# A change to a kernel

A Trainium2 kernel in raw Bass. Each change is traced through the code before it is run; then its result is given, and at the end why.

## The inputs

From the reference program:

~~~python
kernel_name = 'mk_seq_postln_d1_jaxref_r4_981e43'
~~~

The reference program's inputs, by name, type and shape:

~~~text
L0_attn_x: float32 [32, 512, 256]
L0_attn_W_attn: float32 [256, 512]
L0_attn_b_attn: float32 [512]
L0_attn_W_k2: float32 [256, 256]
L0_attn_b_k2: float32 [256]
L0_attn_W_proj: float32 [256, 256]
L0_attn_b_proj: float32 [256]
L0_ffn_router_indices: int32 [512, 2]
L0_ffn_routing_weights: float32 [512, 8]
L0_ffn_gate_up_proj: float32 [8, 256, 512]
L0_ffn_gate_up_proj_bias: float32 [8, 512]
L0_ffn_down_proj: float32 [8, 256, 256]
L0_ffn_down_proj_bias: float32 [8, 256]
~~~

## The kernel

This version passes the check below. Parts that the changes do not touch are left out, as marked.

~~~python
from contextlib import ExitStack
import numpy as np
# ... lines 3 to 8 stand in the diff
ACT = mybir.ActivationFunctionType
P = 128
HEADS, HEAD_DIM = 16, 16
GROUP = 4
GROUPS = HEADS // GROUP
# ... lines 14 to 34 stand in the diff
          (4, 9): ("k2", 0, 4), (5, 9): ("k2", 1, 5)}
N_PIECES = len(PIECES)
RING, KEY_DEPTH, MAX_DEPTH, JUNK = 6, 2, 3, 2
FFN_SLOTS = (3, 4, 5, 7, 8, 9)
def piece_ending(place, slot, ahead, batches):
    if (place, slot) not in PIECES:
        return None
# ... lines 42 to 53 stand in the diff
    assert (tokens, width) == (512, 256) and routed == tokens and inter == width and batches > 1
    end = UNITS * batches
    n_rows = experts * inter2 // P
    last = blocks - 1
    ctx = ExitStack()
    with ctx:
        def sb(name, shape, dt=F32):
            return ctx.enter_context(nc.sbuf_tensor(name, shape, dt))
        def ps(name, cols):
            return ctx.enter_context(nc.psum_tensor(name, [P, cols], F32))
        def sem(name):
            return ctx.enter_context(nc.semaphore(name))
        ident = sb("ident", [P, P])
        wq = sb("wq", [P, halves, 2 * halves, P])
        wk2 = sb("wk2", [P, halves, halves, P])
# ... lines 69 to 97 stand in the diff
        den = sb("den", [P, blocks, GROUP])
        rden = sb("rden", [P, blocks, GROUP])
        stats = sb("stats", [P, blocks, 6])
# ... lines 101 to 103 left out
        rstd = sb("rstd", [P, 5, blocks])
        shift = sb("shift", [P, blocks])
        x1_routed = sb("x1_routed", [P, blocks, width])
        score_t = [ps(f"score_t{i}", 512) for i in range(KEY_DEPTH)]
        score = [ps(f"score{i}", 512) for i in range(MAX_DEPTH)]
        out_t = ps("out_t", 512)
# ... lines 110 to 169 stand in the diff
        EXPERTS_FROM, PER_EXPERT = 10, 6
        n_steps = EXPERTS_FROM + PER_EXPERT * (experts + 1)
        step_times = [SLOTS * u + s for u in range(ffn_first, end) for s in FFN_SLOTS]
# ... lines 173 to 190 left out
        def unit_parts(unit):
            return unit // UNITS, unit % UNITS // GROUPS, unit % GROUPS
# ... lines 193 to 219 left out
        def take_stats(e, m, t, src):
            if t == 0 and m:
                e.wait_ge(s_aggr, m)
            e.bn_stats(stats[:, t, :], src[:, t, :]).then_inc(s_stats, 1)
        def aggregate(e, m):
            e.wait_ge(s_stats, blocks * (m + 1))
            if m:
                e.wait_ge(s_ln, 7 * m)
            for t in range(blocks):
                done = e.bn_aggr(mean_var[:, t, :], stats[:, t, :])
            done.then_inc(s_aggr, 1)
# ... lines 231 to 252 stand in the diff
                b = ahead + 1
                if (place, slot) == (5, 2) and 0 <= b < batches:
                    if b == 0:
                        e.wait_ge(s_const, 2)
                    else:
# ... lines 258 to 266 stand in the diff
                        e.wait_ge(s_apply, blocks)
# ... lines 268 to 294 stand in the diff
                    e.dma_start(out[b].rearrange("(t p) c -> p t c", p=P), resid[:, :, :]).then_inc(s_out, 16)
                if step_at.get(time) == LOADS:
                    e.wait_ge(s_key, SLOTS * last_batch)
                    e.dma_start(chosen_i, router_indices.rearrange("(t p) k -> p t k", p=P)).then_inc(s_fin, 16)
                    e.dma_start(route, routing_weights.rearrange("(t p) k -> p t k", p=P)).then_inc(s_fin, 16)
                    e.dma_start(down_b[0:experts, :], b_down).then_inc(s_fin, 16)
                    e.dma_start(up_b_rows[0:n_rows, :], b_up.rearrange("x (r p) -> (x r) p", p=P)).then_inc(s_fin, 16)
# ... lines 302 to 321 left out
        def _(e):
# ... lines 323 to 337 left out
            for time in times:
                unit, slot = divmod(time, SLOTS)
                place, ahead = unit % UNITS, unit // UNITS
                if 0 <= unit < end and slot % 2:
# ... lines 342 to 344 left out
                    e.wait_ge(s_exp, time + 1)
                    e.affine_select(out=view, in_=view, compare_op=ALU.is_ge, fill=0.0, base=-unit_parts(unit)[1],
                                    pattern=[[0, runs], [0, cut], [1, P]], channel_multiplier=-1).then_inc(s_mask, 1)
                if (place, slot) == (1, 5) and 0 <= ahead - 1 < batches:
                    wide = bass.AP(bias2[:, :].tensor, bias2[:, :].offset, [list(bias2[:, :].ap[0]), [0, blocks], [1, width]])
                    if ahead == 1:
# ... lines 351 to 366 stand in the diff
                    chans = slice(g * GROUP * HEAD_DIM, (g + 1) * GROUP * HEAD_DIM)
                    y = y_sum[b % 2][:, :, chans].rearrange("p t (h d) -> p t h d", d=HEAD_DIM)
                    e.wait_ge(s_normal, done + 1)
                    if a:
                        if g == 0:
                            e.wait_ge(s_value2, GROUPS * (b + 1))
                        e.tensor_tensor(y, y, y_second[g % 2][:, :, :, :], ALU.add).then_inc(s_added, 1)
# ... lines 374 to 399 left out
        def _(e):
            e.preload_act_table_set("natural_log_exp_and_others")
            for time in times:
                unit, slot = divmod(time, SLOTS)
                place, ahead = unit % UNITS, unit // UNITS
                if 0 <= unit < end:
                    pair = time // 2
# ... lines 407 to 414 stand in the diff
                for a, b in ((0, ahead + 1), (1, ahead)):
                    if (place, slot) == ((7, 0), (3, 0))[a] and 0 <= b < batches:
# ... lines 417 to 423 stand in the diff
                    kind, hf, b, n = piece
# ... lines 425 to 461 stand in the diff
                        guess_rstd(e, first_norm(b) + second)
                for second, at in ((0, ((4, 8), (5, 0), (5, 2), (5, 4))), (1, ((6, 8), (7, 0), (7, 2), (7, 4)))):
                    if (place, slot) in at and second <= b < batches:
# ... lines 465 to 490 left out
                if made and made[2] == 1:
                    n = halves * made[0] + made[1]
                    e.wait_ge(s_fsig, n + 1)
                    e.activation(sigm[n % 2], sigm[n % 2], ACT.Ln).then_inc(s_finv, 1)
                    e.wait_ge(s_finv, 2 * n + 1)
                    e.activation(sigm[n % 2], sigm[n % 2], ACT.Exp, scale=-1.0).then_inc(s_finv, 1)
            guess_rstd(e, NORMS - 1)
            for t in range(blocks):
                apply_norm(e, NORMS - 1, t, result, ffn)
# ... lines 500 to 507 stand in the diff
                for h in range(GROUP):
                    n, col = BANK_OF[h, kb]
                    pair = (SLOTS * unit + n) // 2
                    at = n % 2 * 512 + col + first - P * kb
                    if h == 0 or BANK_OF[h, kb][0] // 2 != BANK_OF[h - 1, kb][0] // 2:
                        e.wait_ge(s_mask, pair + 1)
                    done = e.matmul(out_t[32 * h:32 * h + 32, first:first + count], value[:, kb, GROUP * g + h, :],
                                    prob[pair % RING][:, at:at + count], start=start, stop=stop, skip_group_check=True)
                done.then_inc(s_pv, 1)
# ... lines 517 to 553 stand in the diff
                        e.wait_ge(s_value2, GROUPS * b + g + 1)
                    elif g == 0:
                        e.wait_ge(s_value1, b + 1)
                    if unit:
                        e.wait_ge(s_heads, unit)
# ... lines 559 to 564 left out
                    if slot == 2:
                        weigh(unit - 1, 2, 2 * P, 2 * P, stop=True)
                if slot == 5 and 0 <= unit - 1 < end:
# ... lines 568 to 577 stand in the diff
                for c in range(halves):
                    piece = piece_ending(place, slot + 1 - c, ahead, batches)
# ... lines 580 to 589 stand in the diff
                                e.wait_ge(s_attended, 2 * ahead)
# ... lines 591 to 619 stand in the diff
                    for hf in range(halves):
# ... lines 621 to 627 stand in the diff
                                done = e.transpose(misc[:, t * P:(t + 1) * P], y_sum[b % 2][:, t, hf * P:(hf + 1) * P], ident[:, :])
                            done.then_inc(s_yt_pe, 1)
                    for pair in range(2):
                        for j in range(2):
                            if (place, slot) == (2 + pair, 3 + j):
# ... lines 633 to 639 stand in the diff
                                    done = e.matmul(misc[:, j * width:(j + 1) * width], y_t[:, c, t * P:(t + 1) * P], wp[:, c, :],
                                                    start=(c == 0), stop=(c == halves - 1))
                                if j:
                                    done.then_inc(s_proj, 1)
# ... lines 644 to 689 left out
                if made:
# ... lines 691 to 696 left out
                    if (ex, pair) != (0, 0):
                        e.wait_ge(s_facc, 2 * (2 * ex + pair))
                    for j in range(2):
                        t = 2 * pair + j
                        for c in range(halves):
                            done = e.matmul(banks[DOWN][:, j * width:(j + 1) * width], inner[ex % 2][:, c, t * P:(t + 1) * P],
                                            down_w[ex % 2][:, c, :], start=(c == 0), stop=(c == halves - 1))
# ... lines 704 to 728 stand in the diff
                if 0 <= unit + LEAD < end:
                    b, a, g = unit_parts(unit + LEAD)
                    number = time + SLOTS * LEAD
                    for i, (h, qb, col) in enumerate(MAX_BANKS[slot]):
                        head, n = GROUP * g + h, P * (qb + 1)
                        mask = mask_first[:, :] if a and qb == 0 else mask_rows[a][:, tokens - n:tokens]
                        count = MAX_BEFORE[SLOTS] * (unit + LEAD) + MAX_BEFORE[slot] + i
                        if i == 0:
                            e.wait_ge(s_qry, number + 1)
# ... lines 738 to 769 stand in the diff
                    sums = heads[:, :, :, HEAD_DIM]
                    chans = slice(g * GROUP * HEAD_DIM, (g + 1) * GROUP * HEAD_DIM)
                    y = y_sum[b % 2][:, :, chans].rearrange("p t (h d) -> p t h d", d=HEAD_DIM)
                    wide = bass.AP(rden[:, :, :].tensor, rden[:, :, :].offset,
                                   [list(rden[:, :, :].ap[0]), [GROUP, blocks], [1, GROUP], [0, HEAD_DIM]])
                    e.wait_ge(s_turned, unit)
                    if a:
                        e.tensor_scalar(den[:, :, :], sums, 1e-30, None, ALU.max).then_inc(s_den, 1)
# ... lines 778 to 860 left out
                if made and made[2] == 1:
# ... lines 862 to 865 left out
                        e.wait_ge(s_fdn, 2 * (ex - 1))
                    e.tensor_tensor(inner[ex % 2][:, fb, :], lift[n % 2], sigm[n % 2], ALU.mult).then_inc(s_finner, 1)
            e.wait_ge(s_facc, 4 * experts)
# ... lines 869 to 884 stand in the diff
    args.append(nc.dram_tensor("layer_out", shape, F32, kind="ExternalOutput").ap())
    build_layer(nc, *args)
    result = run_bass_kernel_spmd(nc, [arrays], core_ids=[0])
    return result.results[0]["layer_out"]
~~~

## The check

Each version is built for the chip and then run in the instruction-level simulator with its race detector on. The run must end, and the outputs must be finite and agree with the reference within bounds. A version can fail by a data race, a semaphore race, a deadlock, NaN or inf, wrong values, a read of memory that it has not written, or a refusal by the build. The simulator fills memory that was never written with NaN and refuses most reads of bytes that still belong to an earlier tile.

## Change 1, to the kernel above

~~~diff
--- before.py
+++ after.py
@@ -3,6 +3,7 @@
 import concourse.bass as bass
 from concourse import mybir
 F32 = mybir.dt.float32
+F32R = mybir.dt.float32r
 BF16 = mybir.dt.bfloat16
 I32 = mybir.dt.int32
 ALU = mybir.AluOpType
@@ -14,21 +15,22 @@
 UNITS = 2 * GROUPS
 SLOTS = 10
 LEAD = 5
-PARTS_Q = (0, 0, 1, 0, 2, 1)
-PARTS_K = (0, 1, 0, 2, 0, 1)
+HIGH, LOW = 0, 1
+PARTS_Q = (HIGH, HIGH, LOW)
+PARTS_K = (HIGH, LOW, HIGH)
 TERMS = len(PARTS_Q)
 SCORE_ROWS = TERMS * HEAD_DIM
-MAX_PARTS = 3
+MAX_PARTS = 2
+SIDES, SIDE = 2, 64
 MASKED = -1e30
 LN_EPS = 1e-5
 HUGE = 3e38
-TWO_ONES = np.array([0x3F803F80], np.uint32).view(np.float32).item()
 SWIGLU_ALPHA, LIMIT = 1.702, 7.0
 KEY_BANKS = [[(h, 0, 0)] for h in range(4)] + [[(h, 3, 0), (h, 1, 128)] for h in range(4)] + [
-    [(0, 2, 0), (1, 2, 256)], [(2, 2, 0), (3, 2, 256)]]
+    [(0, 2, 0), (2, 2, 256)], [(1, 2, 0), (3, 2, 256)]]
 BANK_OF = {(h, kb): (n, col) for n, parts in enumerate(KEY_BANKS) for h, kb, col in parts}
-MAX_BANKS = [[(h, 3, 0)] for h in range(4)] + [[(h, 2, 0), (h, 0, 384)] for h in range(4)] + [
-    [(0, 1, 0), (1, 1, 256)], [(2, 1, 0), (3, 1, 256)]]
+MAX_BANKS = [[(h, 3, 0)] for h in (1, 0, 3, 2)] + [[(h, 2, 0), (h, 0, 384)] for h in (1, 0, 3, 2)] + [
+    [(1, 1, 0), (3, 1, 256)], [(0, 1, 0), (2, 1, 256)]]
 MAX_BEFORE = [sum(len(b) for b in MAX_BANKS[:n]) for n in range(SLOTS + 1)]
 TRIANGLES = [(512, 2, 1), (512, 2, 1), (512, 2, 2), (512, 2, 2), (256, 4, 1)]
 PIECES = {(7, 9): ("k", 0, 0), (0, 9): ("q", 0, 1), (1, 9): ("k", 1, 2), (2, 9): ("q", 1, 3),
@@ -42,12 +44,13 @@
     kind, hf, turn = PIECES[place, slot]
     b = ahead + (2 if place == UNITS - 1 else 1)
     return (kind, hf, b, N_PIECES * b + turn) if 0 <= b < batches else None
-def build_layer(nc, x, w_attn, b_attn, w_k2, b_k2, w_proj, b_proj,
+def build_layer(nc, x, x_turned, w_attn, b_qk, w_k2, w_proj, b_proj,
                 router_indices, routing_weights, w_up, b_up, w_down, b_down, out):
     batches, tokens, width = x.shape
     blocks = tokens // P
     halves = width // P
-    heads_half = HEADS // halves
+    pairs = HEADS // SIDES
+    pairs_half = pairs // halves
     experts, _, inter2 = w_up.shape
     inter = inter2 // 2
     routed = router_indices.shape[0]
@@ -69,29 +72,29 @@
         wp = sb("wp", [P, halves, width])
         bias_qk = sb("bias_qk", [P, 3 * halves])
         bias2 = sb("bias2", [P, width])
-        stack_q = [sb(f"stack_q{i}", [P, HEADS, tokens], BF16) for i in range(2)]
-        stack_k = [sb(f"stack_k{i}", [P, HEADS, tokens], BF16) for i in range(2)]
-        stack_k2 = [sb(f"stack_k2{i}", [P, HEADS, tokens], BF16) for i in range(2)]
+        stacks_at = nc.sbuf_base
+        stack_q = [sb(f"stack_q{i}", [P, pairs, tokens], F32R) for i in range(2)]
+        stack_k = [sb(f"stack_k{i}", [P, pairs, tokens], F32R) for i in range(2)]
+        stack_k2 = [sb(f"stack_k2{i}", [P, pairs, tokens], F32R) for i in range(2)]
+        prob_at = nc.sbuf_base
         prob = [sb(f"prob{i}", [P, 1024]) for i in range(RING)]
+        ones = nc.alloc_sbuf_tensor_at("ones", [2 * MAX_PARTS, pairs, tokens], F32R, offset=prob_at)
         value1 = sb("value1", [P, blocks, HEADS, 32])
         value2 = sb("value2", [P, blocks, HEADS, 32])
-        x_in = [sb(f"x_in{i}", [P, blocks, width]) for i in range(2)]
+        x_in = sb("x_in", [P, blocks, width])
         x_next = sb("x_next", [P, blocks, width])
         resid = sb("resid", [P, blocks, width])
         y_sum = [sb(f"y_sum{i}", [P, blocks, width]) for i in range(2)]
         y_second = [sb(f"y_second{i}", [P, blocks, GROUP, HEAD_DIM]) for i in range(2)]
         y_t = sb("y_t", [P, halves, tokens])
-        x_t = sb("x_t", [P, halves, tokens])
+        x_t = [sb(f"x_t{i}", [P, halves, tokens]) for i in range(2)]
         heads_t = sb("heads_t", [P, tokens])
-        part_h = [sb(f"part_h{i}", [P, tokens], BF16) for i in range(2)]
-        part_m = [sb(f"part_m{i}", [P, tokens], BF16) for i in range(2)]
-        part_l = [sb(f"part_l{i}", [P, tokens], BF16) for i in range(2)]
-        part_r = [sb(f"part_r{i}", [P, tokens]) for i in range(2)]
-        max_cols = [sb(f"max_cols{i}", [P, 2, HEADS, blocks]) for i in range(2)]
-        neg_h = sb("neg_h", [64, P], BF16)
-        neg_m = sb("neg_m", [64, P], BF16)
-        neg_l = sb("neg_l", [64, P], BF16)
-        neg_r = sb("neg_r", [64, P])
+        part_f = [sb(f"part_f{i}", [P, tokens]) for i in range(2)]
+        part_h = [sb(f"part_h{i}", [P, tokens], F32R) for i in range(2)]
+        part_l = [sb(f"part_l{i}", [P, tokens], F32R) for i in range(2)]
+        max_cols = [sb(f"max_cols{i}", [P, 2, SIDES, pairs, blocks]) for i in range(2)]
+        neg_h = sb("neg_h", [64, P], F32R)
+        neg_l = sb("neg_l", [64, P], F32R)
         mask_rows = [sb(f"mask_rows{i}", [P, tokens], BF16) for i in range(2)]
         mask_first = sb("mask_first", [P, P], BF16)
         junk = [sb(f"junk{i}", [P, tokens], BF16) for i in range(JUNK)]
@@ -110,60 +113,54 @@
         misc = ps("misc", 512)
         turn = ps("turn", 512)
         s_weights, s_rows, s_next, s_resid, s_out = (sem(f"s_{n}") for n in ("weights", "rows", "next", "resid", "out"))
-        s_x = [sem(f"s_x{i}") for i in range(2)]
+        s_x, s_xt = sem("s_x"), [sem(f"s_xt{i}") for i in range(2)]
         s_stack = {(kind, hf): sem(f"s_stack_{kind}{hf}") for kind in ("q", "k", "k2") for hf in range(halves)}
         s_maxrow = [sem(f"s_maxrow{i}") for i in range(2)]
-        s_const, s_ones, s_sorted, s_bias_t, s_bias = (sem(f"s_{n}") for n in ("const", "ones", "sorted", "bias_t", "bias"))
-        s_key, s_qry, s_pv, s_turned, s_xt_pe, s_piece, s_yt_pe, s_proj, s_neg_pe = (
-            sem(f"s_{n}") for n in ("key", "qry", "pv", "turned", "xt_pe", "piece", "yt_pe", "proj", "neg_pe"))
-        s_exp, s_heads, s_xt, s_high, s_mid, s_yt, s_negh, s_negm, s_rstd, s_apply = (
-            sem(f"s_{n}") for n in ("exp", "heads", "xt", "high", "mid", "yt", "negh", "negm", "rstd", "apply"))
-        s_max, s_rest, s_negr, s_value1, s_den, s_rden, s_normal, s_attended, s_stats, s_aggr = (
-            sem(f"s_{n}") for n in ("max", "rest", "negr", "value1", "den", "rden", "normal", "attended", "stats", "aggr"))
-        s_mask, s_low, s_negl, s_value2, s_added, s_biased, s_ln = (
-            sem(f"s_{n}") for n in ("mask", "low", "negl", "value2", "added", "biased", "ln"))
+        s_const, s_ones, s_bias = (sem(f"s_{n}") for n in ("const", "ones", "bias"))
+        s_key, s_qry, s_pv, s_turned, s_piece, s_yt_pe, s_proj, s_neg_pe = (
+            sem(f"s_{n}") for n in ("key", "qry", "pv", "turned", "piece", "yt_pe", "proj", "neg_pe"))
+        s_exp, s_heads, s_full, s_yt, s_negh, s_rstd, s_apply = (
+            sem(f"s_{n}") for n in ("exp", "heads", "full", "yt", "negh", "rstd", "apply"))
+        s_max, s_negl, s_value1, s_den, s_rden, s_normal, s_attended, s_stats, s_aggr = (
+            sem(f"s_{n}") for n in ("max", "negl", "value1", "den", "rden", "normal", "attended", "stats", "aggr"))
+        s_mask, s_split, s_value2, s_added, s_biased, s_ln = (
+            sem(f"s_{n}") for n in ("mask", "split", "value2", "added", "biased", "ln"))
         s_fin, s_fbias = sem("s_fin"), sem("s_fbias")
         s_fup = [sem(f"s_fup{i}") for i in range(2)]
         s_fdown = [sem(f"s_fdown{i}") for i in range(2)]
         s_fturn, s_fcopy, s_coef, s_fadd, s_fgu, s_fgate, s_flift, s_fexp, s_fsig, s_finv, s_fglu, s_finner, s_fdn, s_facc = (
             sem(f"s_{n}") for n in ("fturn", "fcopy", "coef", "fadd", "fgu", "fgate", "flift", "fexp", "fsig", "finv",
                                     "fglu", "finner", "fdn", "facc"))
-        raw_attn = prob[0][:, :].rearrange("p (h n) -> p h n", h=halves)
-        raw_k2 = prob[1][:, 0:halves * width].rearrange("p (h n) -> p h n", h=halves)
-        raw_bias = prob[2][:, 0:width]
-        bias_rows = prob[3][0:3 * halves, 0:P]
-        bias_sorted = prob[3][0:3 * halves, P:2 * P]
-        WEIGHTS = 6 * 16
+        WEIGHTS = 5 * 16
         spare = batches % 2
         last_batch = UNITS * (batches - 1)
         ffn_first = last_batch + UNITS - LEAD
         banks = [score[i][:, :] for i in range(MAX_DEPTH)]
         GATE, UP, DOWN = range(3)
-        def in_stack(stack, first, shape):
-            n = int(np.prod(shape))
-            flat = stack[spare][:, :, :].rearrange("p h t -> p (h t)")[:, 2 * first:2 * (first + n)].bitcast(F32)
-            names = "abcd"[:len(shape)]
-            sizes = dict(zip(names, shape))
-            return flat.rearrange(f"p ({' '.join(names)}) -> p {' '.join(names)}", **sizes)
+        def over_stack(name, stack, first, shape, dt=F32):
+            at = stacks_at + (2 * stack + spare) * pairs * tokens * 4 + 4 * first
+            return nc.alloc_sbuf_tensor_at(name, [P, *shape], dt, offset=at)[:, :] if len(shape) == 1 else \
+                nc.alloc_sbuf_tensor_at(name, [P, *shape], dt, offset=at)[:, :, :]
+        Q, K, K2 = range(3)
         weight_cols = halves * (inter2 + width)
-        up_w = [in_stack(stack_k, i * weight_cols, (halves, inter2)) for i in range(2)]
-        down_w = [in_stack(stack_k, i * weight_cols + halves * inter2, (halves, width)) for i in range(2)]
-        x1_t = in_stack(stack_k, 2 * weight_cols, (halves, tokens))
-        gate = [in_stack(stack_q, (0 + i) * tokens, (tokens,)) for i in range(2)]
-        sigm = [in_stack(stack_q, (2 + i) * tokens, (tokens,)) for i in range(2)]
-        lift = [in_stack(stack_q, (4 + i) * tokens, (tokens,)) for i in range(2)]
-        ffn = in_stack(stack_q, 6 * tokens, (blocks, width))
-        inner = [in_stack(stack_k2, 2048 + halves * tokens * i, (halves, tokens)) for i in range(2)]
-        down_b = in_stack(stack_k2, 0, (width,))
-        up_b = in_stack(stack_k2, 256, (experts * inter2 // P,))
-        chosen = in_stack(stack_k2, 512, (blocks, 2))
-        same = in_stack(stack_k2, 528, (blocks, 2))
-        route = in_stack(stack_k2, 544, (blocks, experts))
-        coef = in_stack(stack_k2, 576, (blocks, experts))
-        coef_t = in_stack(stack_k2, 1024, (tokens,))
-        up_b_rows = in_stack(stack_k2, 1536, (P,))
-        chosen_i = in_stack(stack_k2, 1664, (blocks, 2)).bitcast(I32)
-        up_b_odd = in_stack(stack_k2, 1792, (n_rows,))
+        up_w = [over_stack(f"up_w{i}", K, i * weight_cols, (halves, inter2)) for i in range(2)]
+        down_w = [over_stack(f"down_w{i}", K, i * weight_cols + halves * inter2, (halves, width)) for i in range(2)]
+        x1_t = over_stack("x1_t", K, 2 * weight_cols, (halves, tokens))
+        gate = [over_stack(f"gate{i}", Q, (0 + i) * tokens, (tokens,)) for i in range(2)]
+        sigm = [over_stack(f"sigm{i}", Q, (2 + i) * tokens, (tokens,)) for i in range(2)]
+        lift = [over_stack(f"lift{i}", Q, (4 + i) * tokens, (tokens,)) for i in range(2)]
+        ffn = over_stack("ffn", Q, 6 * tokens, (blocks, width))
+        inner = [over_stack(f"inner{i}", K2, 2048 + halves * tokens * i, (halves, tokens)) for i in range(2)]
+        down_b = over_stack("down_b", K2, 0, (width,))
+        up_b = over_stack("up_b", K2, 256, (experts * inter2 // P,))
+        chosen = over_stack("chosen", K2, 512, (blocks, 2))
+        same = over_stack("same", K2, 528, (blocks, 2))
+        route = over_stack("route", K2, 544, (blocks, experts))
+        coef = over_stack("coef", K2, 576, (blocks, experts))
+        coef_t = over_stack("coef_t", K2, 1024, (tokens,))
+        up_b_rows = over_stack("up_b_rows", K2, 1536, (P,))
+        chosen_i = over_stack("chosen_i", K2, 1664, (blocks, 2), I32)
+        up_b_odd = over_stack("up_b_odd", K2, 1792, (n_rows,))
         gates_rows = up_b_rows[0:n_rows, :].rearrange("r (c two) -> r two c", two=2)
         result = x1_t.rearrange("p h (t c) -> p (h t) c", c=width)
         LOADS, X1_0, X1_1, UP_BIAS, COEF, DOWN_BIAS = 0, 2, 3, 4, 6, 8
@@ -231,22 +228,21 @@
         block = ctx.enter_context(nc.Block())
         @block.sync
         def _(e):
-            e.dma_start(raw_attn, w_attn.rearrange("(h p) n -> p h n", p=P)).then_inc(s_weights, 16)
-            e.dma_start(raw_k2, w_k2.rearrange("(h p) n -> p h n", p=P)).then_inc(s_weights, 16)
+            e.dma_start(x_t[0][:, :, :], x_turned[0].rearrange("(h p) t -> p h t", p=P)).then_inc(s_xt[0], 16)
+            e.dma_start(wq[:, :, :, :], w_attn.rearrange("(h p) (w n) -> p h w n", p=P, n=P)).then_inc(s_weights, 16)
+            e.dma_start(bias_qk[:, :], b_qk).then_inc(s_weights, 16)
+            e.dma_start(wk2[:, :, :, :], w_k2.rearrange("(h p) (w n) -> p h w n", p=P, n=P)).then_inc(s_weights, 16)
+            R, M = SCORE_ROWS, MAX_PARTS
+            e.wait_ge(s_ones, 2)
+            for side in range(SIDES):
+                for i in range(2):
+                    e.dma_start(stack_k[i][SIDE * side + R:SIDE * side + R + M, :, :].bitcast(F32), ones[0:M, :, :].bitcast(F32)).then_inc(s_rows, 16)
+                    e.dma_start(stack_k2[i][SIDE * side + R + M:SIDE * side + R + 2 * M, :, :].bitcast(F32), ones[0:M, :, :].bitcast(F32)).then_inc(s_rows, 16)
+                    e.dma_start(stack_k2[i][SIDE * side + R:SIDE * side + R + M, :, :].bitcast(F32), ones[M:2 * M, :, :].bitcast(F32)).then_inc(s_rows, 16)
+            e.dma_start(x_t[1][:, :, :], x_turned[1].rearrange("(h p) t -> p h t", p=P)).then_inc(s_xt[1], 16)
+            e.dma_start(x_in[:, :, :], x[0].rearrange("(t p) c -> p t c", p=P)).then_inc(s_x, 16)
             e.dma_start(wp[:, :, :], w_proj.rearrange("(h p) n -> p h n", p=P)).then_inc(s_weights, 16)
-            e.dma_start(raw_bias, b_proj.rearrange("(o n) -> o n", o=1).to_broadcast([P, width])).then_inc(s_weights, 16)
-            e.dma_start(prob[3][0:2 * halves, 0:P], b_attn.rearrange("(r p) -> r p", p=P)).then_inc(s_weights, 16)
-            e.dma_start(prob[3][2 * halves:3 * halves, 0:P], b_k2.rearrange("(r p) -> r p", p=P)).then_inc(s_weights, 16)
-            R, M = SCORE_ROWS, MAX_PARTS
-            ones = stack_k2[0][R + M:R + 2 * M, :, :]
-            e.wait_ge(s_ones, 1)
-            e.dma_start(stack_k[0][R:R + M, :, :], ones).then_inc(s_rows, 16)
-            e.dma_start(stack_k[1][R:R + M, :, :], ones).then_inc(s_rows, 16)
-            e.dma_start(stack_k2[1][R + M:R + 2 * M, :, :], ones).then_inc(s_rows, 16)
-            e.wait_ge(s_ones, 2)
-            e.dma_start(stack_k2[1][R:R + M, :, :], stack_k2[0][R:R + M, :, :]).then_inc(s_rows, 16)
-            for b in range(2):
-                e.dma_start(x_in[b][:, :, :], x[b].rearrange("(t p) c -> p t c", p=P)).then_inc(s_x[b], 16)
+            e.dma_start(bias2[:, :], b_proj.rearrange("(o n) -> o n", o=1).to_broadcast([P, width])).then_inc(s_weights, 16)
             for time in times:
                 unit, slot = divmod(time, SLOTS)
                 place, ahead = unit % UNITS, unit // UNITS
@@ -258,9 +254,13 @@
                         e.wait_ge(s_value2, GROUPS * b)
                     e.dma_start(x_next[:, 0:last, :], x[b, 1:1 + last * P, :].rearrange("(t p) c -> p t c", p=P)).then_inc(s_next, 16)
                     e.dma_start(x_next[0:P - 1, last, :], x[b, 1 + last * P:tokens, :]).then_inc(s_next, 16)
-                    if b + 2 < batches:
+                    if b + 1 < batches:
                         e.wait_ge(s_value1, b + 1)
-                        e.dma_start(x_in[b % 2][:, :, :], x[b + 2].rearrange("(t p) c -> p t c", p=P)).then_inc(s_x[b % 2], 16)
+                        e.dma_start(x_in[:, :, :], x[b + 1].rearrange("(t p) c -> p t c", p=P)).then_inc(s_x, 16)
+                b = ahead + 3
+                if (place, slot) == (6, 0) and 2 <= b < batches:
+                    e.wait_ge(s_piece, N_PIECES * (b - 1))
+                    e.dma_start(x_t[b % 2][:, :, :], x_turned[b].rearrange("(h p) t -> p h t", p=P)).then_inc(s_xt[b % 2], 16)
                 b = ahead - 1
                 if (place, slot) == (1, 0) and 0 <= b < batches:
                     if b == 1:
@@ -268,27 +268,31 @@
                     elif b > 1:
                         e.wait_ge(s_out, 16 * (b - 1))
                     e.dma_start(resid[:, :, :], x[b].rearrange("(t p) c -> p t c", p=P)).then_inc(s_resid, 16)
-                ended = time - 6
+                ended = time - 5
                 piece = piece_ending(ended // SLOTS % UNITS, ended % SLOTS, ended // SLOTS // UNITS, batches)
                 if piece:
                     kind, hf, b, n = piece
                     stack = {"q": stack_q, "k": stack_k, "k2": stack_k2}[kind][b % 2]
-                    parts = part_h[n % 2], part_m[n % 2], part_l[n % 2]
-                    e.wait_ge(s_low, n + 1)
+                    parts = part_h[n % 2], part_l[n % 2]
+                    e.wait_ge(s_split, 2 * n + 2)
                     if b >= 2:
                         reader = UNITS * (b - 2) + (0 if kind == "k" else GROUPS) + (hf + 1) * GROUPS // halves - 1
                         e.wait_ge(s_key, SLOTS * (reader + 1))
                     for term, part in enumerate(PARTS_Q if kind == "q" else PARTS_K):
-                        e.dma_start(stack[term * HEAD_DIM:(term + 1) * HEAD_DIM, hf * heads_half:(hf + 1) * heads_half, :],
-                                    parts[part][:, :]).then_inc(s_stack[kind, hf], 16)
+                        for side in range(SIDES):
+                            row = SIDE * side + term * HEAD_DIM
+                            e.dma_start(stack[row:row + HEAD_DIM, hf * pairs_half:(hf + 1) * pairs_half, :].bitcast(F32),
+                                        parts[part][SIDE * side:SIDE * (side + 1), :].bitcast(F32)).then_inc(s_stack[kind, hf], 16)
                 for a, b in ((0, ahead + 1), (1, ahead)):
                     if (place, slot) == ((7, 2), (3, 2))[a] and 0 <= b < batches:
                         e.wait_ge(s_negl, 2 * b + a + 1)
                         if b >= 2:
                             e.wait_ge(s_key, SLOTS * UNITS * (b - 1))
-                        for part, tile in enumerate((neg_h, neg_m, neg_l)):
-                            row = SCORE_ROWS + MAX_PARTS * a + part
-                            e.dma_start(stack_q[b % 2][row:row + 1, :, :], tile[:, :]).then_inc(s_maxrow[a], 16)
+                        for part, tile in enumerate((neg_h, neg_l)):
+                            for side in range(SIDES):
+                                row = SIDE * side + SCORE_ROWS + MAX_PARTS * a + part
+                                e.dma_start(stack_q[b % 2][row:row + 1, :, :].bitcast(F32),
+                                            tile[32 * side:32 * (side + 1), :].bitcast(F32)).then_inc(s_maxrow[a], 16)
                 b = ahead - 1
                 if (place, slot) == (7, 5) and 1 <= b < batches:
                     e.wait_ge(s_apply, blocks * (first_norm(b) + 2))
@@ -351,16 +355,17 @@
                         e.wait_ge(s_bias, 1)
                     e.wait_ge(s_resid, 16 * ahead)
                     e.tensor_tensor(resid[:, :, :], resid[:, :, :], wide, ALU.add).then_inc(s_biased, 1)
-                ended = time - 5
+                ended = time - 3
                 piece = piece_ending(ended // SLOTS % UNITS, ended % SLOTS, ended // SLOTS // UNITS, batches)
                 if piece:
                     n, i = piece[3], piece[3] % 2
-                    e.wait_ge(s_mid, n + 1)
-                    e.tensor_tensor(part_l[i][:, :], part_r[i][:, :], part_m[i][:, :], ALU.subtract).then_inc(s_low, 1)
-                for a, b in ((0, ahead + 1), (1, ahead)):
-                    if (place, slot) == ((7, 2), (3, 2))[a] and 0 <= b < batches:
-                        e.wait_ge(s_negm, 2 * b + a + 1)
-                        e.tensor_tensor(neg_l[:, :], neg_r[:, :], neg_m[:, :], ALU.subtract).then_inc(s_negl, 1)
+                    e.wait_ge(s_full, n + 1)
+                    if n >= 2:
+                        was, was_hf = [v[:2] for v in PIECES.values() if v[2] == (n - 2) % N_PIECES][0]
+                        e.wait_ge(s_stack[was, was_hf], 16 * TERMS * SIDES * ((n - 2) // N_PIECES + 1))
+                    e.tensor_copy(part_h[i][:, :], part_f[i][:, :]).then_inc(s_split, 1)
+                    e.wait_ge(s_split, 2 * n + 1)
+                    e.tensor_tensor(part_l[i][:, :], part_f[i][:, :], part_h[i][:, :].bitcast(F32), ALU.subtract).then_inc(s_split, 1)
                 done = unit - 2
                 if slot == 0 and 0 <= done < end:
                     b, a, g = unit_parts(done)
@@ -407,8 +412,6 @@
                     if slot % 2 == 0 and pair >= RING:
                         u, k = divmod(pair - RING, SLOTS // 2)
                         e.wait_ge(s_pv, GROUP * u + (1, 1, 3, 3, 4)[k])
-                    if time < RING and slot == 0:
-                        e.wait_ge(s_bias, 1)
                     e.wait_ge(s_key, time + 1)
                     e.activation(prob[pair % RING][:, slot % 2 * 512:slot % 2 * 512 + 512], score_t[time % KEY_DEPTH][:, :], ACT.Exp,
                                  scale=1.0 / np.sqrt(HEAD_DIM).item()).then_inc(s_exp, 1)
@@ -417,7 +420,7 @@
                         m = 2 * b + a
                         e.wait_ge(s_neg_pe, m + 1)
                         if m:
-                            e.wait_ge(s_maxrow[1 - a], 48 * (b + a))
+                            e.wait_ge(s_maxrow[1 - a], 16 * MAX_PARTS * SIDES * (b + a))
                         e.activation(neg_h[:, :], turn[0:64, 0:P], ACT.Copy, scale=-1.0).then_inc(s_negh, 1)
                 piece = piece_ending(place, slot, ahead, batches)
                 if piece:
@@ -425,37 +428,20 @@
                     column = {"q": hf, "k": halves + hf, "k2": 2 * halves + hf}[kind]
                     e.wait_ge(s_piece, n + 1)
                     if n >= 2:
-                        was, was_hf, turn_of = [v for v in PIECES.values() if v[2] == (n - 2) % N_PIECES][0]
-                        e.wait_ge(s_stack[was, was_hf], 16 * TERMS * ((n - 2) // N_PIECES + 1))
-                    e.activation(part_h[n % 2][:, :], misc[:, :], ACT.Identity, bias=bias_qk[:, column:column + 1]).then_inc(s_high, 1)
+                        e.wait_ge(s_split, 2 * (n - 1))
+                    e.activation(part_f[n % 2][:, :], misc[:, :], ACT.Identity, bias=bias_qk[:, column:column + 1]).then_inc(s_full, 1)
                 if slot == 3 and 0 <= unit - 1 < end:
                     e.wait_ge(s_pv, GROUP * unit)
                     if unit >= 2:
                         e.wait_ge(s_turned, unit - 1)
                     e.activation(heads_t[:, :], out_t[:, :], ACT.Copy).then_inc(s_heads, 1)
                 for hf in range(halves):
-                    if (place, slot) == ((7, 3), (7, 6))[hf] and 0 <= ahead + 2 < batches:
-                        b = ahead + 2
-                        e.wait_ge(s_xt_pe, halves * b + hf + 1)
-                        if b:
-                            e.wait_ge(s_piece, N_PIECES * b)
-                        e.activation(x_t[:, hf, :], misc[:, :], ACT.Copy).then_inc(s_xt, 1)
                     if (place, slot) == ((1, 3), (1, 6))[hf] and 0 <= ahead - 1 < batches:
                         b = ahead - 1
                         e.wait_ge(s_yt_pe, halves * b + hf + 1)
                         if b:
                             e.wait_ge(s_proj, 2 * b)
                         e.activation(y_t[:, hf, :], misc[:, :], ACT.Copy).then_inc(s_yt, 1)
-                ended = time - 5
-                piece = piece_ending(ended // SLOTS % UNITS, ended % SLOTS, ended // SLOTS // UNITS, batches)
-                if piece:
-                    n = piece[3]
-                    e.wait_ge(s_rest, n + 1)
-                    e.activation(part_m[n % 2][:, :], part_r[n % 2][:, :], ACT.Copy).then_inc(s_mid, 1)
-                for a, b in ((0, ahead + 1), (1, ahead)):
-                    if (place, slot) == ((7, 2), (3, 2))[a] and 0 <= b < batches:
-                        e.wait_ge(s_negr, 2 * b + a + 1)
-                        e.activation(neg_m[:, :], neg_r[:, :], ACT.Copy).then_inc(s_negm, 1)
                 b = ahead - 1
                 for second, at in ((0, (4, 5)), (1, (6, 5))):
                     if (place, slot) == at and second <= b < batches:
@@ -500,8 +486,6 @@
         @block.tensor
         def _(e):
             e.wait_ge(s_const, 11)
-            e.wait_ge(s_sorted, 1)
-            e.transpose(misc[:, 0:3 * halves], bias_sorted, ident[0:3 * halves, 0:3 * halves]).then_inc(s_bias_t, 1)
             def weigh(unit, kb, first, count, start=False, stop=False):
                 b, a, g = unit_parts(unit)
                 value = value2 if a else value1
@@ -517,37 +501,48 @@
             for time in times:
                 unit, slot = divmod(time, SLOTS)
                 place, ahead = unit % UNITS, unit // UNITS
-                if 0 <= unit < end:
+                here, later = 0 <= unit < end, 0 <= unit + LEAD < end
+                if here:
                     b, a, g = unit_parts(unit)
-                    keys = (stack_k2 if a else stack_k)[b % 2]
-                    rows = SCORE_ROWS + MAX_PARTS * (a + 1)
                     if slot == 0 and g == 0:
                         if unit == 0:
-                            e.wait_ge(s_rows, 64)
-                        e.wait_ge(s_maxrow[a], 48 * (b + 1))
+                            e.wait_ge(s_rows, 12 * 16)
+                        e.wait_ge(s_maxrow[a], 16 * MAX_PARTS * SIDES * (b + 1))
                     if time >= KEY_DEPTH:
                         e.wait_ge(s_exp, time - KEY_DEPTH + 1)
-                    for h, kb, col in KEY_BANKS[slot]:
-                        head, n = GROUP * g + h, tokens - P * kb
-                        done = e.matmul(score_t[time % KEY_DEPTH][:, col:col + n], keys[0:rows, head, kb * P:(kb + 1) * P],
-                                        stack_q[b % 2][0:rows, head, kb * P:tokens], start=True, stop=True)
-                    done.then_inc(s_key, 1)
-                if 0 <= unit + LEAD < end:
+                if later:
                     b, a, g = unit_parts(unit + LEAD)
-                    keys = (stack_k2 if a else stack_k)[b % 2]
                     number = time + SLOTS * LEAD
                     if slot == 0 and g % (GROUPS // halves) == 0:
                         hf = g * halves // GROUPS
-                        e.wait_ge(s_stack["q", hf], 16 * TERMS * (b + 1))
-                        e.wait_ge(s_stack["k2" if a else "k", hf], 16 * TERMS * (b + 1))
+                        e.wait_ge(s_stack["q", hf], 16 * TERMS * SIDES * (b + 1))
+                        e.wait_ge(s_stack["k2" if a else "k", hf], 16 * TERMS * SIDES * (b + 1))
                     if number >= MAX_DEPTH:
                         u, n = divmod(number - MAX_DEPTH, SLOTS)
                         e.wait_ge(s_max, MAX_BEFORE[SLOTS] * u + MAX_BEFORE[n + 1])
-                    for h, qb, col in MAX_BANKS[slot]:
-                        head, n = GROUP * g + h, P * (qb + 1)
-                        done = e.matmul(score[number % MAX_DEPTH][:, col:col + n], stack_q[b % 2][0:SCORE_ROWS, head, qb * P:(qb + 1) * P],
-                                        keys[0:SCORE_ROWS, head, 0:n], start=True, stop=True)
-                    done.then_inc(s_qry, 1)
+                for i in range(2):
+                    if here and i < len(KEY_BANKS[slot]):
+                        b, a, g = unit_parts(unit)
+                        h, kb, col = KEY_BANKS[slot][i]
+                        pair, side = divmod(GROUP * g + h, SIDES)
+                        rows = slice(SIDE * side, SIDE * side + SCORE_ROWS + MAX_PARTS * (a + 1))
+                        keys = (stack_k2 if a else stack_k)[b % 2]
+                        n = tokens - P * kb
+                        done = e.matmul(score_t[time % KEY_DEPTH][:, col:col + n], keys[rows, pair, kb * P:(kb + 1) * P],
+                                        stack_q[b % 2][rows, pair, kb * P:tokens], start=True, stop=True)
+                        if i == len(KEY_BANKS[slot]) - 1:
+                            done.then_inc(s_key, 1)
+                    if later and i < len(MAX_BANKS[slot]):
+                        b, a, g = unit_parts(unit + LEAD)
+                        h, qb, col = MAX_BANKS[slot][i]
+                        pair, side = divmod(GROUP * g + h, SIDES)
+                        rows = slice(SIDE * side, SIDE * side + SCORE_ROWS)
+                        keys = (stack_k2 if a else stack_k)[b % 2]
+                        n = P * (qb + 1)
+                        done = e.matmul(score[number % MAX_DEPTH][:, col:col + n], stack_q[b % 2][rows, pair, qb * P:(qb + 1) * P],
+                                        keys[rows, pair, 0:n], start=True, stop=True)
+                        if i == len(MAX_BANKS[slot]) - 1:
+                            done.then_inc(s_qry, 1)
                 if slot == 6 and 0 <= unit < end:
                     b, a, g = unit_parts(unit)
                     if a:
@@ -568,10 +563,10 @@
                     e.wait_ge(s_heads, unit)
                     if unit >= 2:
                         e.wait_ge(s_normal, unit - 1)
-                    if place == 0 and ahead < batches:
-                        e.wait_ge(s_negr, 2 * ahead + 1)
-                    if place == 4:
-                        e.wait_ge(s_negr, 2 * ahead + 2)
+                    if place == 7 and ahead + 1 < batches:
+                        e.wait_ge(s_negl, 2 * (ahead + 1) + 1)
+                    if place == 3:
+                        e.wait_ge(s_negl, 2 * ahead + 2)
                     for t in range(blocks):
                         done = e.transpose(turn[:, t * P:(t + 1) * P], heads_t[:, t * P:(t + 1) * P], ident[:, :])
                     done.then_inc(s_turned, 1)
@@ -580,10 +575,12 @@
                     if piece:
                         kind, hf, b, n = piece
                         if c == 0:
+                            if n == 0:
+                                e.wait_ge(s_weights, WEIGHTS)
                             if n % N_PIECES == 0:
-                                e.wait_ge(s_xt, halves * (b + 1))
+                                e.wait_ge(s_xt[b % 2], 16 * (b // 2 + 1))
                             if n:
-                                e.wait_ge(s_rest, n)
+                                e.wait_ge(s_full, n)
                             if place == 1 and ahead >= 1:
                                 e.wait_ge(s_yt, halves * ahead)
                             if place == 4 and ahead >= 1:
@@ -591,29 +588,15 @@
                             if place == 2 and ahead >= 1:
                                 e.wait_ge(s_attended, 2 * ahead - 1)
                         w = wk2[:, c, hf, :] if kind == "k2" else wq[:, c, hf + (0 if kind == "q" else halves), :]
-                        done = e.matmul(misc[:, :], w, x_t[:, c, :], start=(c == 0), stop=(c == halves - 1))
+                        done = e.matmul(misc[:, :], w, x_t[b % 2][:, c, :], start=(c == 0), stop=(c == halves - 1))
                         if c == halves - 1:
                             done.then_inc(s_piece, 1)
-                for hf in range(halves):
-                    if (place, slot) == ((7, 2), (7, 5))[hf] and 0 <= ahead + 2 < batches:
-                        b = ahead + 2
-                        if hf == 0:
-                            e.wait_ge(s_x[b % 2], 16 * (b // 2 + 1))
-                            if b:
-                                e.wait_ge(s_rest, N_PIECES * b)
-                            else:
-                                e.wait_ge(s_bias, 1)
-                        else:
-                            e.wait_ge(s_xt, halves * b + 1)
-                        for t in range(blocks):
-                            done = e.transpose(misc[:, t * P:(t + 1) * P], x_in[b % 2][:, t, hf * P:(hf + 1) * P], ident[:, :])
-                        done.then_inc(s_xt_pe, 1)
                 for a, b in ((0, ahead + 1), (1, ahead)):
                     if (place, slot) == ((7, 0), (3, 0))[a] and 0 <= b < batches:
                         e.wait_ge(s_max, MAX_BEFORE[SLOTS] * (UNITS * b + GROUPS * (a + 1)))
                         if unit >= 2:
                             e.wait_ge(s_normal, unit - 1)
-                        e.transpose(turn[0:64, 0:P], max_cols[b % 2][:, a, :, :].rearrange("p h q -> p (h q)"),
+                        e.transpose(turn[0:64, 0:P], max_cols[b % 2][:, a, :, :, :].rearrange("p s h q -> p (s h q)"),
                                     ident[:, :]).then_inc(s_neg_pe, 1)
                 b = ahead - 1
                 if 0 <= b < batches:
@@ -621,7 +604,7 @@
                         if (place, slot) == ((1, 2), (1, 5))[hf]:
                             if hf == 0:
                                 e.wait_ge(s_added, GROUPS * (b + 1))
-                                e.wait_ge(s_rest, min(N_PIECES * (b + 2) + 2, N_PIECES * batches))
+                                e.wait_ge(s_full, min(N_PIECES * (b + 2) + 2, N_PIECES * batches))
                             else:
                                 e.wait_ge(s_yt, halves * b + 1)
                             for t in range(blocks):
@@ -633,7 +616,7 @@
                                 t = 2 * pair + j
                                 if j == 0:
                                     e.wait_ge(s_yt, halves * (b + 1))
-                                    e.wait_ge(s_rest, min(N_PIECES * (b + 2) + 3 + pair, N_PIECES * batches))
+                                    e.wait_ge(s_full, min(N_PIECES * (b + 2) + 3 + pair, N_PIECES * batches))
                                     if pair:
                                         e.wait_ge(s_attended, 2 * b + 1)
                                 for c in range(halves):
@@ -704,25 +687,13 @@
                     done.then_inc(s_fdn, 1)
         @block.vector
         def _(e):
-            R = SCORE_ROWS
-            rows = lambda n: stack_k2[0][R:R + n, :, :].rearrange("p h t -> p (h t)").bitcast(F32)
-            e.memset(rows(2 * MAX_PARTS), TWO_ONES).then_inc(s_ones, 1)
+            e.memset(ones[0:2 * MAX_PARTS, :, :].bitcast(F32), 0.0).then_inc(s_ones, 1)
             e.wait_ge(s_ones, 1)
-            e.memset(rows(MAX_PARTS), 0.0).then_inc(s_ones, 1)
+            e.memset(ones[0:MAX_PARTS, :, :].bitcast(F32), 1.0).then_inc(s_ones, 1)
             e.wait_ge(s_const, 11)
             e.memset(mask_first[0:1, 0:1], 0.0)
             e.wait_ge(s_weights, WEIGHTS)
-            for piece in range(2 * halves):
-                e.tensor_copy(wq[:, :, piece, :].rearrange("p c (d h) -> p c d h", d=HEAD_DIM),
-                              raw_attn[:, :, piece * P:(piece + 1) * P].rearrange("p c (h d) -> p c d h", d=HEAD_DIM))
-            for hf in range(halves):
-                e.tensor_copy(wk2[:, :, hf, :].rearrange("p c (d h) -> p c d h", d=HEAD_DIM),
-                              raw_k2[:, :, hf * P:(hf + 1) * P].rearrange("p c (h d) -> p c d h", d=HEAD_DIM))
-            e.tensor_tensor(bias2[:, :], raw_bias, raw_bias, ALU.add)
-            e.tensor_copy(bias_sorted.rearrange("r (d h) -> r d h", d=HEAD_DIM),
-                          bias_rows.rearrange("r (h d) -> r d h", d=HEAD_DIM)).then_inc(s_sorted, 1)
-            e.wait_ge(s_bias_t, 1)
-            e.tensor_copy(bias_qk[:, :], misc[:, 0:3 * halves]).then_inc(s_bias, 1)
+            e.tensor_tensor(bias2[:, :], bias2[:, :], bias2[:, :], ALU.add).then_inc(s_bias, 1)
             for time in times:
                 unit, slot = divmod(time, SLOTS)
                 place, ahead = unit % UNITS, unit // UNITS
@@ -738,32 +709,22 @@
                         if count >= JUNK:
                             e.wait_ge(s_max, count - JUNK + 1)
                         e.tensor_tensor_reduce(junk[count % JUNK][:, 0:n], score[number % MAX_DEPTH][:, col:col + n], mask, 1.0, -3e38,
-                                               ALU.add, ALU.max, max_cols[b % 2][:, a, head, qb:qb + 1]).then_inc(s_max, 1)
+                                               ALU.add, ALU.max, max_cols[b % 2][:, a, head % SIDES, head // SIDES, qb:qb + 1]).then_inc(s_max, 1)
                 if (place, slot) == (5, 2) and 0 <= ahead + 1 < batches:
                     b = ahead + 1
-                    e.wait_ge(s_x[b % 2], 16 * (b // 2 + 1))
+                    e.wait_ge(s_x, 16 * (b + 1))
                     if b:
                         e.wait_ge(s_pv, GROUP * (UNITS * (b - 1) + GROUPS))
                     e.tensor_copy(value1[:, :, :, 0:HEAD_DIM],
-                                  x_in[b % 2][:, :, :].rearrange("p t (h d) -> p t h d", d=HEAD_DIM)).then_inc(s_value1, 1)
-                ended = time - 1
-                piece = piece_ending(ended // SLOTS % UNITS, ended % SLOTS, ended // SLOTS // UNITS, batches)
-                if piece:
-                    kind, hf, b, n = piece
-                    column = {"q": hf, "k": halves + hf, "k2": 2 * halves + hf}[kind]
-                    e.wait_ge(s_high, n + 1)
-                    if n >= 2:
-                        e.wait_ge(s_low, n - 1)
-                    e.scalar_tensor_tensor(out=part_r[n % 2][:, :], in0=misc[:, :], scalar=bias_qk[:, column:column + 1],
-                                           in1=part_h[n % 2][:, :], op0=ALU.add, op1=ALU.subtract).then_inc(s_rest, 1)
+                                  x_in[:, :, :].rearrange("p t (h d) -> p t h d", d=HEAD_DIM)).then_inc(s_value1, 1)
                 for a, b in ((0, ahead + 1), (1, ahead)):
                     if (place, slot) == ((7, 1), (3, 1))[a] and 0 <= b < batches:
                         m = 2 * b + a
                         e.wait_ge(s_negh, m + 1)
                         if m:
-                            e.wait_ge(s_negl, m)
-                        e.scalar_tensor_tensor(out=neg_r[:, :], in0=turn[0:64, 0:P], scalar=-1.0, in1=neg_h[:, :],
-                                               op0=ALU.mult, op1=ALU.subtract).then_inc(s_negr, 1)
+                            e.wait_ge(s_maxrow[1 - a], 16 * MAX_PARTS * SIDES * (b + a))
+                        e.scalar_tensor_tensor(out=neg_l[:, :], in0=turn[0:64, 0:P], scalar=-1.0, in1=neg_h[:, :].bitcast(F32),
+                                               op0=ALU.mult, op1=ALU.subtract).then_inc(s_negl, 1)
                 if slot == 6 and 0 <= unit - 1 < end:
                     b, a, g = unit_parts(unit - 1)
                     heads = turn[:, :].rearrange("p (t h w) -> p t h w", t=blocks, h=GROUP)
@@ -869,16 +830,26 @@
             for t in range(blocks):
                 take_stats(e, NORMS - 1, t, ffn)
             aggregate(e, NORMS - 1)
-NAMES = ["L0_attn_x", "L0_attn_W_attn", "L0_attn_b_attn", "L0_attn_W_k2", "L0_attn_b_k2", "L0_attn_W_proj",
+NAMES = ["L0_attn_x", "x_turned", "L0_attn_W_attn", "b_qk", "L0_attn_W_k2", "L0_attn_W_proj",
          "L0_attn_b_proj", "L0_ffn_router_indices", "L0_ffn_routing_weights", "L0_ffn_gate_up_proj",
          "L0_ffn_gate_up_proj_bias", "L0_ffn_down_proj", "L0_ffn_down_proj_bias"]
+def by_side(a):
+    lead, n = a.shape[:-1], a.shape[-1] // (HEADS * HEAD_DIM)
+    a = a.reshape(*lead, n, 2, HEADS // 4, SIDES, HEAD_DIM)
+    return np.moveaxis(a, -3, -1).reshape(*lead, -1)
 def kernel(**inputs):
     import concourse.bacc as bacc
     from concourse.bass_utils import run_bass_kernel_spmd
     nc = bacc.Bacc("TRN2", target_bir_lowering=False, num_devices=1)
+    laid = dict(inputs)
+    laid["x_turned"] = np.swapaxes(np.asarray(inputs["L0_attn_x"]), 1, 2)
+    laid["L0_attn_W_attn"] = by_side(np.asarray(inputs["L0_attn_W_attn"]))
+    laid["L0_attn_W_k2"] = by_side(np.asarray(inputs["L0_attn_W_k2"]))
+    rows = [by_side(np.asarray(inputs[n])).reshape(-1, P) for n in ("L0_attn_b_attn", "L0_attn_b_k2")]
+    laid["b_qk"] = np.concatenate(rows).T
     arrays, args = {}, []
     for name in NAMES:
-        a = np.ascontiguousarray(inputs[name])
+        a = np.ascontiguousarray(laid[name])
         arrays[name] = a
         args.append(nc.dram_tensor(name, a.shape, mybir.dt.from_np(a.dtype), kind="ExternalInput").ap())
     shape = arrays["L0_attn_x"].shape
~~~

### Trace

1. The hunks in order.
- Constants: F32R added; TERMS 6→3, SCORE_ROWS 96→48, MAX_PARTS 3→2, sides of 64 partitions; slots 8 and 9 of KEY_BANKS and all of MAX_BANKS reordered.
- Allocations: F32R stacks by pairs, `ones` over `prob`, one `x_in`, two `x_t`, `part_f/h/l`, `neg_h/l`, `max_cols` by side.
- Semaphores: `s_xt[i]`, `s_full`, `s_split` in; eleven or more out. Late FFN views become `over_stack`.
- Sync: prologue loads, row copies, x and x_turned reloads, stack copies at time-5, max-row copies.
- Pool: split of each piece at time-3; the `neg_l` step leaves.
- Scalar: the `s_bias` wait before exp leaves; `part_f` replaces `part_h`; the x_t, mid and neg_m copies leave.
- Tensor: key and max matmuls interleaved by side; turn, misc and x_t waits; x transposes leave.
- Vector: prologue, max destination, value1 source, `neg_l`.
- Host: `by_side`, `x_turned`, `b_qk`.

2. Space. In bytes: ident to bias2 9,752; stacks 6×16,384=98,304; prob 24,576; values 16,384; x_in, x_next, resid 12,288; y_sum 8,192; y_second 2,048; y_t 4,096; x_t 8,192; heads_t 2,048; parts 12,288; max_cols 1,024; neg 1,024; masks 2,304; junk 2,048; den, rden, stats 224; rstd, shift 96; x1_routed 4,096. The sum is 208,984 of about 212,992. Lines 101 to 103 are left out, among them `mean_var`. Growth over the passing version is 2,048 (parts) - 256 (neg) = 1,792. About 4,000 bytes remain for three allocations, so an overflow is possible only if one of them is large; not shown.

3. Aliases. `stacks_at` is taken after bias2, and a stack is 8·512·4=16,384 bytes, matching `(2 * stack + spare) * pairs * tokens * 4`. In K: weight_cols = 2·(512+256) = 1,536, and 2·1,536+1,024 = 4,096 words, exactly one stack. In K2: 2,048+2·1,024 = 4,096. Loads wait `s_key >= SLOTS*last_batch`, after every reader of the spare buffer. Closed.

4. `ones` covers 16,384 bytes, prob[0] to prob[3]. Could exp overwrite it while the row copies still read, now that the `s_bias` wait is gone? Exp 0 waits `s_key >= 1`; key 0 follows `e.wait_ge(s_rows, 12 * 16)`, and 2 sides × 2 buffers × 3 copies = 12. All copies have landed by then. The two memsets are ordered by `s_ones`, and the copies wait for 2. The printed removed writers of prob (raw weights) are gone too. Closed by the `s_rows` wait.

5. Row contents. stack_k rows 48-49 are ones; stack_k2 48-49 zeros, 50-51 ones. Key a=0 reads 50 rows, a=1 reads 52; q rows 48-49 hold max a=0, 50-51 a=1. Side 1 adds 64, so the last is row 115. Writing rows 50-51 at (3,2) while unit 3 reads rows 0-49 touches different partitions. Terms: q (H,H,L) with k (H,L,H) give HH, HL, LH.

6. Host layout. `by_side` takes channel hf·128+pair·32+side·16+d to side·64+d·4+pair. The copy reads partitions 64·side.. (d, pair) into rows d and 4 pairs. It matches. Matmul uses head→(head//2, head%2), the same. Bias columns: q 0-1, k 2-3, k2 4-5, matching `column`. Max rows: index side·32+pair·4+q, copied as `tile[32*side:32*(side+1)]` onto [8 pairs, 512]. Matches.

7. Row tiles. The Trainium skill (PSUM) says two TensorE writes from different row tiles of one tiling mode into one bank × quadrant collide. Do two sides ever share a bank in flight? Key slot 4 writes h=0 twice; slot 8 h 0 and 2 (side 0); slot 9 h 1 and 3 (side 1). Max slot 8 h 1 and 3, slot 9 h 0 and 2. Key and max go to different banks. Reuse of score_t after 2 slots waits `s_exp`, of score after 3 waits `s_max`; each implies that the old matmul finished. Other printed matmuls use all 128 rows. Closed.

8. Bank contents after reordering: kb=2 of heads 0,2 in bank 8, heads 1,3 in 9; weigh uses `BANK_OF` and 8//2 = 9//2 = 4, so one `s_mask` pair still covers all. TRIANGLES' fifth entry masks four runs of 256, symmetric in head. MAX_BEFORE counts are unchanged.

9. Piece pipeline. Piece 0: PE waits `s_weights` 80 (five DMAs: wq, bias_qk, wk2, wp, bias2) and `s_xt[0]` 16; Scalar writes part_f[0]; Pool waits `s_full` 1, increments s_split to 1, waits 1, then to 2; sync waits 2. Piece 2: Scalar waits s_split 2, so part_f[0] is free; Pool waits s_stack["k",0] 16·3·2 = 96, equal to six copies. Piece 8 looks at n-2=6: 96·2=192. Last piece follows the same formula. Within Pool the second operation waits for the first.

10. misc: each next piece waits `s_full n`; y transposes wait s_full N(b+2)+2 (pieces up to (0,9)), projections +3 and +4. Vector no longer reads misc, so s_full is enough. Closed.

11. x_t: load b=2 at (6,0), ahead -1, waits s_piece 6, all of batch 0; its readers start at (7,9), ahead 0. Does sync stall others? Piece 5 ended at (5,9), before. x_in: load b+1 waits s_value1 b+1; value1 waits s_x 16(b+1), one load at a time. Closed.

12. turn and neg. m=0: act after s_neg_pe 1; neg_l after s_negh 1. m=1: both wait s_maxrow[0] 64 = 4 copies. m=2: s_maxrow[1] 64. The next turn write: place 7 waits s_negl 2(ahead+1)+1, m = 2(ahead+1), made at (7,0)-(7,1), before slot 5; place 3 waits 2·ahead+2. For m=0 at unit -1 no turn transposes run until unit 1, and key 0 already waits s_maxrow[0] 64, which follows neg_l. Closed.

13. Deadlock through the grouped waits? Key at time t now also waits s_max for t-3 in vector order and the stack copies. Unit 3 slot 0 needs q hf0 and k hf0 of batch 1, copied at (1,4) and (0,4). Unit 5 slot 0 needs q hf1, copied at (3,4). Unit 7 needs k2 hf0, copied at (5,4). Unit -3 slot 0 needs q hf1 of batch 0, copied at unit -5 slot 4. All precede, and vector steps up to t-3 wait for earlier PE slots only. For b=2 the copy of q hf0 waits for unit 5's keys, issued at unit 9. No cycle.

14. Operands. F32R stack copies bitcast both sides to F32, so no cast on HWDGE. Producers of high and low (Pool copy and subtract, Scalar copy, Vector STT) write F32R. STT takes one PSUM tensor, one SBUF. Matmul operands both start at 0 or 64. The Trainium skill does not state a rounding check on fp32r inputs, nor the F32R precision; two parts suggest it is adequate but this stays the open point, with step 2.

15. No fault was found. The riskiest new access is `ones` inside prob, closed by the `s_rows` wait before key 0; next the two row tiles, closed by the bank order. The remaining risk is F32R handling and the unprinted allocations. The forecast is a pass.

Verdict before the run: it passes the check (chance of passing: 80 in 100).

### Result

The version passed the check. It also gave the right result on a Trainium2 chip.

## Why change 1 passed

A near version failed with a data race:

~~~text
PsumBankConflict: PSUM bank conflict (core 0): PE WRITE(turn) and the earlier DVE READ(turn) both use PSUM bank 7, partitions 0-31, and nothing orders them: the earlier instruction is DVE instruction #9449 and engine PE is only synchronized with DVE instructions through #9448.
[cut]
~~~

From that version to this one:

~~~diff
--- before.py
+++ after.py
@@ -564,7 +564,7 @@
                     if unit >= 2:
                         e.wait_ge(s_normal, unit - 1)
-                    if place == 0 and ahead < batches:
-                        e.wait_ge(s_negl, 2 * ahead + 1)
-                    if place == 4:
+                    if place == 7 and ahead + 1 < batches:
+                        e.wait_ge(s_negl, 2 * (ahead + 1) + 1)
+                    if place == 3:
                         e.wait_ge(s_negl, 2 * ahead + 2)
                     for t in range(blocks):
~~~

The easiest place to break was the reuse of `turn`. Vector reads it at `(7, 1)` and `(3, 1)` to make `neg_l`, and four slots later PE overwrites it with the `heads_t` transposes.

In the kernel before the change, Scalar's `e.wait_ge(s_negr, 2 * b + a + 1)` for `neg_m` at `(3, 2)` came ahead of its `heads_t` copy at slot 3. PE's `e.wait_ge(s_heads, unit)` therefore covered the Vector read. The change deletes that Scalar step, so `s_heads` no longer carries the order. While `later` holds, PE's `s_max` wait at slot 5 reaches the maxima of slot 2, which Vector issues after the read. At place 3 of the last batch, `unit + LEAD` equals `end` and that cover ends.

`if place == 3:` with `e.wait_ge(s_negl, 2 * ahead + 2)` closes this: m is 2·ahead+1, so the count is exactly its own increment. The near version waited only at places 0 and 4, after the overwrite. Its message names PE's write and DVE's read of `turn`, one instruction short (#9449 against #9448). That the pair is the last batch's place 3 is likely; the message does not name the slot. The deciding rule, one bank and quadrant never used by two engines at once, is in the message and in the Trainium skill's PSUM page.

The trace in hindsight. The forecast was right. Step 12 decided it: it matched the place 7 and place 3 counts to the `neg_l` increments. It did not notice that removing Scalar's `neg_m` wait took the old order out of `s_heads`, nor that `s_max` stops covering at the last batch's place 3, and step 15 ranked `ones` and the row tiles as riskier. Two side remarks of the trace are false, and neither changes the forecast. Step 10 says that Vector no longer reads `misc`, so that `s_full` is enough. Only the reads for the pieces and for `bias_qk` are gone: the projections still go to `misc`, and PE still waits on `s_attended` before later pieces and projections overwrite them. That Vector makes that read is likely, since `s_attended` stands among Vector's semaphores, but the lines are left out. Step 11 starts the readers of the reloaded `x_t` at (7, 9). Since `piece_ending(place, slot + 1 - c, ahead, batches)` puts the c = 0 matmul one slot earlier, they start at (7, 8), still after the load. The result settles the open doubts of steps 2 and 14: the unprinted allocations fit, and the build and the chip took the F32R operands with sufficient precision. Step 2 rested on left-out lines, and step 14's precision on a guess.

To carry over. When a change deletes an engine's step, list what its wait ordered for later increments on that engine's queue, then check each reuse of a PSUM bank, the last trips included, where look-ahead waits have ended.
